# A change to a kernel

A Trainium2 kernel in Tile for eight cores. Each change is traced through the code before it is run; then its result is given, and at the end why.

## The inputs

From the reference program:

~~~python
kernel_name = 'mk_xattn_ffn_d1_seqx_r4_017173'
~~~

The reference program's inputs, by name, type and shape, before any split over the cores:

~~~text
x: bfloat16 [16, 256, 256]
ctx_1024: bfloat16 [16, 256, 256]
L0_xattn_Wi: bfloat16 [256, 256]
L0_xattn_bi: bfloat16 [256]
L0_xattn_Wg: bfloat16 [256, 256]
L0_xattn_bg: bfloat16 [256]
L0_xattn_A: bfloat16 [256, 256]
L0_xattn_Bm: bfloat16 [256, 256]
L0_xattn_Wo: bfloat16 [256, 256]
L0_xattn_bo: bfloat16 [256]
L0_xattn_decay: bfloat16 [1, 16, 1]
L0_ffn_w_gate: bfloat16 [1024, 256]
L0_ffn_w_up: bfloat16 [1024, 256]
L0_ffn_w_down: bfloat16 [256, 1024]
~~~

## The kernel

This version passes the check below.

~~~python
from concourse import bass, mybir
from concourse.masks import make_identity
F32 = mybir.dt.float32
BF16 = mybir.dt.bfloat16
I32 = mybir.dt.int32
ACT = mybir.ActivationFunctionType
ALU = mybir.AluOpType
AX = mybir.AxisListType
L = 4
K = 256 // L
NB = 2
NT = NB * K
PAD = 2
SWEEPS = 3
TOL = 2.0 ** -7
MAGIC = 1.5 * 2.0 ** 23
TMAGIC = 192.0
D = 256
INNER = 1024
GROUPS = [list(range(8))]
def input_shard_spec():
    ax = ("core_a", "core_b", "hbm")
    return {"x": (ax, None, None), "ctx_1024": (ax, None, None)}
def kernel(tc, ins, outs):
    nc = tc.nc
    v, s, g, t, sy = nc.vector, nc.scalar, nc.gpsimd, nc.tensor, nc.sync
    out = outs[0]
    with tc.sbuf_pool(name="const", bufs=1) as cp, tc.sbuf_pool(name="work", bufs=3) as wp, \
            tc.psum_pool(name="ps", bufs=2) as pp, tc.psum_pool(name="po", bufs=1) as pp1:
        def ps(tag, dtype=F32, n=512):
            pool = pp if tag in "TGU" else pp1
            return pool.tile([128, n], dtype, name="p" + tag, tag=tag)
        def col(n, nm, dt=F32):
            return cp.tile([128, n], dt, name=nm)
        def load(eng, nm, src, shape):
            z = cp.tile(shape, BF16, name=nm)
            eng.dma_start(out=z[:], in_=src)
            return z
        def row(eng, nm):
            return load(eng, "r" + nm, ins["L0_xattn_" + nm].rearrange("(o d) -> o d", o=1), [1, D])
        def mat(eng, nm):
            return load(eng, "n" + nm, ins["L0_xattn_" + nm].rearrange("(c p) i -> p c i", p=128), [128, 2, D])
        small = {}
        ctx = load(sy, "ctx", ins["ctx_1024"].rearrange("b (k j) d -> (b k) j d", j=L), [128, L, D])
        xt = load(s, "xt", ins["x"].rearrange("b (k j) d -> (b k) j d", j=L), [128, L, D])
        dec_row = load(sy, "dec_row", ins["L0_xattn_decay"].rearrange("a h c -> a (h c)"), [1, 16])
        small["Wi"] = mat(sy, "Wi")
        bi_row = row(sy, "bi")
        small["Wg"] = mat(sy, "Wg")
        bg_row = row(sy, "bg")
        small["Bm"] = mat(sy, "Bm")
        small["A"] = mat(sy, "A")
        wgate = load(sy, "wgate", ins["L0_ffn_w_gate"].rearrange("(c p) i -> p c i", p=128), [128, 8, D])
        wup = load(sy, "wup", ins["L0_ffn_w_up"].rearrange("(c p) i -> p c i", p=128), [128, 8, D])
        small["Wo"] = mat(sy, "Wo")
        bo_row = row(sy, "bo")
        wdown = load(sy, "wdown", ins["L0_ffn_w_down"].rearrange("(c p) i -> p c i", p=128), [128, 2, INNER])
        idb = col(128, "idb", BF16)
        make_identity(nc, idb[:])
        dummy = col(1, "dummy")
        v.memset(dummy[:], 0.0)
        s.activation(dummy[:], dummy[:], ACT.Silu)
        onesb = col(128, "onesb", BF16)
        v.memset(onesb[:], 1.0)
        ones_row = cp.tile([1, 256], BF16, name="ones_row")
        v.memset(ones_row[:], 1.0)
        onesf = col(1, "onesf")
        v.memset(onesf[:], 1.0)
        neghalf = col(L, "neghalf")
        v.memset(neghalf[:], -0.5)
        magicb = col(1, "magicb")
        v.memset(magicb[:], MAGIC)
        dec = col(2, "dec")
        dec_rep = cp.tile([1, D], BF16, name="dec_rep")
        idf = col(128, "idf")
        onesff = col(128, "onesff")
        kv = cp.tile([128, 2, NB, 256], F32, name="kv")
        rr = cp.tile([128, 2, NB, 256], F32, name="rr")
        st6 = cp.tile([128, L, 6], F32, name="st6")
        mv = cp.tile([128, L, 2], F32, name="mv")
        rs, nmr = col(L, "rs"), col(L, "nmr")
        bghalf = col(2, "bghalf")
        wT = {}
        wmean, wscl = col(3, "wmean"), col(3, "wscl")
        wguT = [cp.tile([128, 2, INNER], BF16, name="wguT%d" % i) for i in range(2)]
        wdT = cp.tile([128, 8, D], BF16, name="wdT")
        big = [(w, w[:].rearrange("p c i -> p (c i)")) for w in (wgate, wup, wdown)]
        xh = cp.tile([128, L, D], F32, name="xh")
        rrj = rr[:].rearrange("p h b (k j) -> p h j (b k)", j=L)
        GJ = 2
        NG = GJ * NT
        gate = [[cp.tile([128, GJ, 2, K], BF16, name="gate%d%d" % (q, b)) for b in range(NB)] for q in range(L // GJ)]
        cc = [[cp.tile([128, GJ, 2, K], BF16, name="cc%d%d" % (q, b)) for b in range(NB)] for q in range(L // GJ)]
        st = [[cp.tile([128, 2, K], BF16, name="st%d%d" % (j, b)) for b in range(NB)] for j in range(L - 1)]
        se = [[cp.tile([128, 2, PAD + K], BF16, name="se%d%d" % (j, b)) for b in range(NB)] for j in range(2)]
        def ctx_T(hf):
            cps = ps("T", BF16, 512)
            cps3 = cps[:].rearrange("p (j n) -> p j n", j=L)
            for j in range(L):
                t.transpose(cps3[:, j, :], ctx[:, j, hf * 128:(hf + 1) * 128], idb[:])
            s.activation(kv[:, hf].rearrange("p b (k j) -> p (b k) j", j=L),
                         cps3.rearrange("p j n -> p n j"), ACT.Square)
        def stats(q):
            h = slice(2 * q, 2 * q + 2)
            for i in range(2 * q, 2 * q + 2):
                v.bn_stats(st6[:, i, :], xt[:, i, :])
                v.bn_aggr(mv[:, i, :], st6[:, i, :])
            ve = col(2, "ve%d" % q)
            g.tensor_scalar(ve[:], mv[:, h, 1], 1e-5, None, op0=ALU.add)
            g.tensor_tensor(rs[:, h], ve[:], neghalf[:, 0:2], op=ALU.pow)
        def neg_mean(q):
            h = slice(2 * q, 2 * q + 2)
            v.scalar_tensor_tensor(nmr[:, h], mv[:, h, 0], -1.0, rs[:, h], op0=ALU.mult, op1=ALU.mult)
        def scan(hf):
            for b in range(NB):
                v.tensor_tensor_scan(rr[:, hf, b, :], dec[:, hf:hf + 1].to_broadcast([128, 256]), kv[:, hf, b, :], 0.0,
                                     op0=ALU.mult, op1=ALU.add)
        def small_T(nm):
            p = ps("T", BF16, 512)
            p3 = p[:].rearrange("p (i o) -> p i o", i=2)
            for oc in range(2):
                for ic in range(2):
                    t.transpose(p3[:, ic, oc * 128:(oc + 1) * 128], small[nm][:, oc, ic * 128:(ic + 1) * 128], idb[:])
            d = cp.tile([128, 2, D], BF16, name="t" + nm)
            s.copy(d[:], p3)
            wT[nm] = d
        def neg_half_A():
            d2 = cp.tile([128, 2, D], BF16, name="tAh")
            g.tensor_scalar(d2[:], wT["A"][:], -0.5, 0.0, op0=ALU.mult, op1=ALU.add)
            wT["Ah"] = d2
        wabs = [cp.tile([128, 2048], BF16, name="wabs%d" % i) for i in range(3)]
        wpart = col(3, "wpart")
        def prep_abs(i, q):
            sl = slice(q * 1024, (q + 1) * 1024)
            v.tensor_scalar(wabs[i][:, sl].bitcast(mybir.dt.uint16), big[i][1][:, sl].bitcast(mybir.dt.uint16), 0x7FFF,
                            None, op0=ALU.bitwise_and)
        def prep_sum(i):
            pw = ps("T")
            for q in range(16):
                t.matmul(pw[:, 0:1], wabs[i][:, q * 128:(q + 1) * 128], onesb[:, 0:1], start=(q == 0), stop=(q == 15))
            v.tensor_copy(wpart[:, i:i + 1], pw[:, 0:1])
        def prep_mean(i):
            pw = ps("T")
            t.matmul(pw[:, 0:1], onesff[:], wpart[:, i:i + 1], start=True, stop=True)
            v.tensor_scalar(wmean[:, i:i + 1], pw[:, 0:1], 1.0 / (D * INNER), 1e-5, op0=ALU.mult, op1=ALU.max)
            v.reciprocal(wscl[:, i:i + 1], wmean[:, i:i + 1])
        def prep_scale(i, q):
            sl = slice(q * 1024, (q + 1) * 1024)
            wf = big[i][1]
            g.tensor_scalar(wf[:, sl], wf[:, sl], wscl[:, i:i + 1], TMAGIC, op0=ALU.mult, op1=ALU.add)
        def prep_clip(i, q):
            sl = slice(q * 1024, (q + 1) * 1024)
            wf = big[i][1]
            v.tensor_scalar(wf[:, sl], wf[:, sl], TMAGIC - 1.0, TMAGIC + 1.0, op0=ALU.max, op1=ALU.min)
        def prep_T(i, q):
            w = big[i][0]
            p = ps("T", BF16, 512)
            if i < 2:
                oh, ic = q // 2, q % 2
                for c in range(4):
                    t.transpose(p[:, c * 128:(c + 1) * 128], w[:, oh * 4 + c, ic * 128:(ic + 1) * 128], idb[:])
                d = wguT[i][:, ic, oh * 512:(oh + 1) * 512]
            else:
                for c in range(2):
                    for oc in range(2):
                        t.transpose(p[:, c * 256 + oc * 128:c * 256 + (oc + 1) * 128],
                                    w[:, oc, (q * 2 + c) * 128:(q * 2 + c + 1) * 128], idb[:])
                d = wdT[:, q * 2:(q + 1) * 2, :].rearrange("p c o -> p (c o)")
            s.activation(d[:, 0:256], p[:, 0:256], ACT.Copy, bias=-TMAGIC)
            v.tensor_scalar(d[:, 256:512], p[:, 256:512], -TMAGIC, None, op0=ALU.add)
        def high(z):
            return z[:].rearrange("p h n -> p (h n)").bitcast(BF16).rearrange("p (h n e) -> p h n e", h=2, e=2)[:, :, :, 1]
        def group(q):
            def gt(nm, dt):
                return cp.tile([128, 2, NG], dt, name="%s%d" % (nm, q))
            def mm(p, w, part, start, stop):
                for m in range(2):
                    for k in range(2):
                        t.matmul(p[:, m * NG:(m + 1) * NG], wT[w][:, k, m * 128:(m + 1) * 128], part[:, k, :],
                                 start=start and m == 0 and k == 0, stop=stop and m == 1 and k == 1,
                                 skip_group_check=True)
            neg_mean(q)
            for j in range(q * GJ, (q + 1) * GJ):
                s.activation(xh[:, j, :], xt[:, j, :], ACT.Identity, bias=nmr[:, j:j + 1], scale=rs[:, j:j + 1])
            p = ps("G")
            p4 = p[:].rearrange("p (h j n) -> p h j n", h=2, j=GJ)
            for j in range(GJ):
                for hf in range(2):
                    t.transpose(p4[:, hf, j, :], xh[:, q * GJ + j, hf * 128:(hf + 1) * 128], idf[:])
            pi = ps("U")
            for m in range(2):
                t.matmul(pi[:, m * NG:(m + 1) * NG], bi_row[:, m * 128:(m + 1) * 128], ones_row[:, :NG],
                         start=(m == 0), stop=False, skip_group_check=True)
            yield
            ret, retl = gt("ret", F32), gt("retl", BF16)
            for hf in range(2):
                v.tensor_tensor(ret[:, hf].rearrange("p (j n) -> p j n", j=GJ), p4[:, hf],
                                rrj[:, hf, q * GJ:(q + 1) * GJ, :], op=ALU.mult)
            mm(pi, "Wi", high(ret), False, False)
            yield
            v.tensor_tensor(retl[:], ret[:], high(ret), op=ALU.subtract)
            mm(pi, "Wi", retl, False, True)
            inp, inpl = gt("inp", F32), gt("inpl", BF16)
            s.copy(inp[:], pi[:].rearrange("p (h n) -> p h n", h=2))
            yield
            ph = ps("G")
            mm(ph, "Wg", high(inp), True, False)
            pc = ps("OP"[q])
            mm(pc, "Bm", high(inp), True, False)
            v.tensor_tensor(inpl[:], inp[:], high(inp), op=ALU.subtract)
            mm(ph, "Wg", inpl, False, True)
            yield
            mm(pc, "Bm", inpl, False, False)
            th, uu, ul = gt("th", F32), gt("uu", F32), gt("ul", BF16)
            for m in range(2):
                s.activation(th[:, m], ph[:, m * NG:(m + 1) * NG], ACT.Tanh, bias=bghalf[:, m:m + 1], scale=0.5)
            v.scalar_tensor_tensor(uu[:], th[:], 1.0, inp[:], op0=ALU.subtract, op1=ALU.mult)
            mm(pc, "Ah", high(uu), False, False)
            yield
            v.tensor_tensor(ul[:], uu[:], high(uu), op=ALU.subtract)
            mm(pc, "Ah", ul, False, True)
            for b in range(NB):
                g.tensor_scalar(gate[q][b][:].rearrange("p j h k -> p h j k"),
                                th[:].rearrange("p h (j b k) -> p h j b k", j=GJ, b=NB)[:, :, :, b, :],
                                0.5, 0.5, op0=ALU.mult, op1=ALU.add)
            for b in range(NB):
                s.copy(cc[q][b][:].rearrange("p j h k -> p h j k"),
                       pc[:].rearrange("p (h j b k) -> p h j b k", h=2, j=GJ, b=NB)[:, :, :, b, :])
            yield
        ordered = {mybir.EngineType.PE, mybir.EngineType.DVE, mybir.EngineType.Activation, mybir.EngineType.Pool}
        with tc.manual_schedule(engines=ordered):
            pwarm = ps("G")
            for _ in range(22):
                t.matmul(pwarm[:, 0:128], onesb[:], onesb[:], start=True, stop=True)
            v.tensor_copy(idf[:], idb[:])
            v.memset(onesff[:], 1.0)
            ctx_T(0)
            ctx_T(1)
            stats(0)
            v.tensor_copy(dec_rep[:].rearrange("o (h r) -> o h r", h=16),
                          dec_row[:].unsqueeze(2).to_broadcast([1, 16, 16]))
            pdc = ps("O")
            for m in range(2):
                t.matmul(pdc[:, m:m + 1], dec_rep[:, m * 128:(m + 1) * 128], ones_row[:, 0:1], start=True, stop=True)
            stats(1)
            v.tensor_copy(dec[:], pdc[:, 0:2])
            scan(0)
            small_T("Wi")
            g0, g1 = group(0), group(1)
            next(g0)
            small_T("Wg")
            pb = ps("P")
            for m in range(2):
                t.matmul(pb[:, m:m + 1], bg_row[:, m * 128:(m + 1) * 128], ones_row[:, 0:1], start=True, stop=True)
            scan(1)
            next(g1)
            next(g0)
            small_T("Bm")
            prep_abs(0, 0)
            next(g1)
            small_T("A")
            neg_half_A()
            next(g0)
            next(g1)
            v.tensor_scalar(bghalf[:], pb[:, 0:2], 0.5, None, op0=ALU.mult)
            prep_abs(0, 1)
            next(g0)
            prep_sum(0)
            next(g1)
            prep_mean(0)
            prep_abs(1, 0)
            next(g0)
            prep_scale(0, 0)
            prep_abs(1, 1)
            next(g1)
            prep_sum(1)
            prep_mean(1)
            next(g0)
            prep_abs(2, 0)
            next(g1)
            prep_scale(0, 1)
        small_T("Wo")
        prep_clip(0, 0)
        prep_abs(2, 1)
        prep_sum(2)
        prep_mean(2)
        for z in se:
            for b in range(NB):
                g.memset(z[b][:, :, 0:PAD], 0.0)
        def step(b, j, prev, dst, first):
            p = ps("GU"[b], F32, 2 * K)
            p3 = p[:].rearrange("p (h k) -> p h k", h=2)
            t.matmul(p[:], idb[:], cc[j // GJ][b][:, j % GJ].rearrange("p h k -> p (h k)"), start=True, stop=first,
                     skip_group_check=True)
            if not first:
                x = wp.tile([128, 2, K], BF16, name="gs%d" % b)
                v.tensor_tensor(x[:], gate[j // GJ][b][:, j % GJ], prev, op=ALU.mult)
                for k in range(2):
                    for m in range(2):
                        t.matmul(p3[:, m, :], wT["A"][:, k, m * 128:(m + 1) * 128], x[:, k, :], start=False,
                                 stop=(k == 1 and m == 1), skip_group_check=True)
            s.activation(dst, p3, ACT.Tanh)
        def sweep(src, dst, first=False, between=None):
            for j in range(L):
                for b in range(NB):
                    prev = src[b][:, :, PAD - 1:PAD - 1 + K] if j == 0 else st[j - 1][b][:]
                    step(b, j, prev, dst[b][:, :, PAD:] if j == L - 1 else st[j][b][:], first and j == 0)
                if between:
                    between()
        def chain(*fs):
            return lambda: [f() for f in fs]
        def P(f, *a):
            return lambda: f(*a)
        pieces = [chain(P(prep_T, 0, 0), P(prep_clip, 0, 1), P(prep_scale, 1, 0)),
                  chain(P(prep_T, 0, 1), P(prep_scale, 1, 1)),
                  chain(P(prep_T, 0, 2), P(prep_clip, 1, 0)),
                  chain(P(prep_T, 0, 3), P(prep_scale, 2, 0)),
                  chain(P(prep_T, 1, 0), P(prep_clip, 1, 1), P(prep_scale, 2, 1)),
                  P(prep_T, 1, 1),
                  chain(P(prep_T, 1, 2), P(prep_clip, 2, 0)),
                  chain(P(prep_T, 1, 3), P(prep_clip, 2, 1)),
                  P(prep_T, 2, 0), P(prep_T, 2, 1), P(prep_T, 2, 2), P(prep_T, 2, 3)]
        def piece():
            if pieces:
                pieces.pop(0)()
        for m in range(SWEEPS):
            sweep(se[(m + 1) % 2], se[m % 2], m == 0, piece)
        last = se[(SWEEPS - 1) % 2]
        old = se[SWEEPS % 2]
        dd = cp.tile([128, NB, 2, K], F32, name="dd")
        for b in range(NB):
            v.tensor_tensor(dd[:, b], last[b][:, :, PAD:], old[b][:, :, PAD:], op=ALU.subtract)
        dmx, bad = col(1, "dmx"), col(1, "bad")
        v.tensor_reduce(dmx[:], dd[:].rearrange("p b h n -> p (b h n)"), axis=AX.X, op=ALU.max,
                        apply_absolute_value=True)
        v.tensor_scalar(bad[:], dmx[:], TOL, None, op0=ALU.is_gt)
        pf = ps("P")
        t.matmul(pf[0:1, 0:1], bad[:], onesf[:], start=True, stop=True)
        flag = cp.tile([1, 1], I32, name="flag")
        v.tensor_copy(flag[:], pf[0:1, 0:1])
        every = [cp.tile([128, 8, D], BF16, name="every%d" % j) for j in range(L)]
        mine = [cp.tile([128, D], BF16, name="mine%d" % j) for j in range(L)]
        keep = [{nm: cp.tile([128] + shape, dt, name="%s_%d" % (nm, j)) for nm, shape, dt in
                 (("x2", [D], F32), ("xqT", [2, 128], BF16), ("ag", [2], F32))} for j in range(L)]
        ov = out.rearrange("(r b) (k j) d -> (b k) r j d", r=8, j=L)
        def wt(shape, dt, nm):
            return wp.tile([128] + shape, dt, name=nm)
        def head(j):
            kp = keep[j]
            po = ps("O", F32, D)
            t.matmul(po[:], ones_row[:, 0:128], bo_row[:], start=True, stop=False, skip_group_check=True)
            t.matmul(po[:], idb[:], xt[:, j, :], start=False, stop=False, skip_group_check=True)
            for k in range(2):
                for b in range(NB):
                    sj = last[b][:, k, PAD:] if j == L - 1 else st[j][b][:, k, :]
                    t.matmul(po[b * K:(b + 1) * K, :], sj, wT["Wo"][:, k, :], start=False, stop=(k == 1),
                             skip_group_check=True)
            f6, fm = wt([6], F32, "f6"), wt([2], F32, "fm")
            v.bn_stats(f6[:], po[:])
            v.bn_aggr(fm[:], f6[:])
            s.copy(kp["x2"][:], po[:])
            fv, fr = wt([1], F32, "fv"), wt([1], F32, "fr")
            g.tensor_scalar(fv[:], fm[:, 1:2], 1e-5, None, op0=ALU.add)
            g.tensor_tensor(fr[:], fv[:], neghalf[:, 0:1], op=ALU.pow)
            xc, am = wt([D], F32, "xc"), wt([1], F32, "am")
            v.tensor_scalar(xc[:], po[:], fm[:, 0:1], None, op0=ALU.subtract)
            v.tensor_reduce(am[:], xc[:], axis=AX.X, op=ALU.max, apply_absolute_value=True)
            t1, sc = wt([1], F32, "t1"), wt([1], F32, "sc")
            v.tensor_scalar(t1[:], am[:], fr[:], 1e-5, op0=ALU.mult, op1=ALU.max)
            v.reciprocal(sc[:], t1[:])
            v.tensor_scalar(sc[:], sc[:], fr[:], 127.0, op0=ALU.mult, op1=ALU.mult)
            v.tensor_scalar(xc[:], xc[:], sc[:], MAGIC, op0=ALU.mult, op1=ALU.add)
            xq = wt([D], BF16, "xq")
            v.tensor_scalar(xq[:], xc[:], MAGIC + 127.0, MAGIC, op0=ALU.min, op1=ALU.subtract)
            g.tensor_scalar(kp["ag"][:], wmean[:, 0:2], t1[:], 1.0 / 127.0, op0=ALU.mult, op1=ALU.mult)
            pt = ps("T", BF16, 256)
            for k in range(2):
                t.transpose(pt[:, k * 128:(k + 1) * 128], xq[:, k * 128:(k + 1) * 128], idb[:])
            v.tensor_scalar(kp["xqT"][:].rearrange("p k n -> p (k n)"), pt[:], -128.0, None, op0=ALU.max)
        hid = [{} for _ in range(L)]
        def mid(j):
            kp = keep[j]
            sg, hh, hm = wt([INNER], F32, "sg"), wt([INNER], F32, "hh"), wt([2], F32, "hm")
            hid[j].update(hh=hh, hm=hm)
            for q in range(2):
                sl = slice(q * 512, (q + 1) * 512)
                pg, pu = ps("G"), ps("U")
                for k in range(2):
                    t.matmul(pg[:], kp["xqT"][:, k, :], wguT[0][:, k, sl], start=(k == 0), stop=(k == 1))
                for k in range(2):
                    t.matmul(pu[:], kp["xqT"][:, k, :], wguT[1][:, k, sl], start=(k == 0), stop=(k == 1))
                s.activation(sg[:, sl], pg[:], ACT.Silu, scale=kp["ag"][:, 0:1])
                v.tensor_tensor(hh[:, sl], sg[:, sl], pu[:], op=ALU.mult)
                v.tensor_reduce(hm[:, q:q + 1], hh[:, sl], axis=AX.X, op=ALU.max, apply_absolute_value=True)
        def tail(j):
            kp = keep[j]
            hh, hm = hid[j]["hh"], hid[j]["hm"]
            t2, hs, hd = wt([1], F32, "t2"), wt([1], F32, "hs"), wt([1], F32, "hd")
            v.tensor_tensor(t2[:], hm[:, 0:1], hm[:, 1:2], op=ALU.max)
            v.tensor_scalar(t2[:], t2[:], kp["ag"][:, 1:2], 1e-5, op0=ALU.mult, op1=ALU.max)
            v.reciprocal(hs[:], t2[:])
            v.tensor_scalar(hs[:], hs[:], kp["ag"][:, 1:2], 127.0, op0=ALU.mult, op1=ALU.mult)
            g.tensor_scalar(hd[:], t2[:], wmean[:, 2:3], 1.0 / 127.0, op0=ALU.mult, op1=ALU.mult)
            hq, hqT = wt([INNER], BF16, "hq"), wt([8, 128], BF16, "hqT")
            pd = ps("P", F32, D)
            for q in range(2):
                sl = slice(q * 512, (q + 1) * 512)
                s.activation(hh[:, sl], hh[:, sl], ACT.Identity, bias=magicb[:], scale=hs[:])
                g.tensor_scalar(hq[:, sl], hh[:, sl], 1.0, -MAGIC, op0=ALU.mult, op1=ALU.add)
                pq = ps("T", BF16, 512)
                for c in range(4):
                    t.transpose(pq[:, c * 128:(c + 1) * 128], hq[:, (q * 4 + c) * 128:(q * 4 + c + 1) * 128], idb[:])
                v.tensor_scalar(hqT[:, q * 4:(q + 1) * 4, :].rearrange("p c n -> p (c n)"), pq[:], 127.0, -128.0,
                                op0=ALU.min, op1=ALU.max)
                for c in range(q * 4, (q + 1) * 4):
                    t.matmul(pd[:], hqT[:, c, :], wdT[:, c, :], start=(c == 0), stop=(c == 7))
            v.scalar_tensor_tensor(mine[j][:], pd[:], hd[:], kp["x2"][:], op0=ALU.mult, op1=ALU.add)
        head(0)
        while pieces:
            piece()
        head(1)
        rv = nc.values_load(flag[0:1, 0:1], min_val=0, max_val=128)
        with tc.If(rv > 0):
            with tc.For_i(0, K, 1):
                sweep(last, last)
            head(0)
            head(1)
        with tc.collective(replica_groups=GROUPS, shared_outs=[e[:] for e in every], sems=L) as c:
            def send(j):
                inc = c.remote_dma_broadcast_einops(every[j][:], mine[j][:], remote_sem=c.sems[j],
                                                    repeat="R p f -> S p R f")
                c.wait_inc(c.sems[j], inc, acquire=[every[j][:]])
                (sy, s)[j % 2].dma_start(out=ov[:, :, j, :], in_=every[j][:])
            for j in range(L):
                mid(j)
                tail(j)
                send(j)
                if j + 2 < L:
                    head(j + 2)
~~~

## The check

Each version is built for the chip and then run in the instruction-level simulator with its race detector on. The run must end, and the outputs must be finite and agree with the reference within bounds. A version can fail by a data race, a semaphore race, a deadlock, NaN or inf, wrong values, a read of memory that it has not written, or a refusal by the build. The simulator fills memory that was never written with NaN and refuses most reads of bytes that still belong to an earlier tile. Tile gives a tile its slot at its first write; tiles of one tag take their slots in the order in which the code first writes them, while other ready work may be reordered; a deadlock over slots is found when the kernel is built.

## Change 1, to the kernel above

~~~diff
--- before.py
+++ after.py
@@ -21,15 +21,176 @@
 def input_shard_spec():
     ax = ("core_a", "core_b", "hbm")
     return {"x": (ax, None, None), "ctx_1024": (ax, None, None)}
+PE, DVE, ACTE, POOL, SP = "pe", "dve", "act", "pool", "sp"
+ENGINES = {mybir.EngineType.PE, mybir.EngineType.DVE, mybir.EngineType.Activation, mybir.EngineType.Pool}
+SAME = {PE: 0.0, DVE: 0.13, ACTE: 0.15, POOL: 0.12, SP: 0.0}
+CROSS = 0.17
+def _size(ap):
+    d = str(ap.dtype)
+    return 4 if "32" in d else 2 if "16" in d else 1
+def _region(ap):
+    pstride, pn = ap.ap[0]
+    pstride = max(pstride, 1)
+    p0, off = divmod(ap.offset, pstride)
+    if pn == 1 and len(ap.ap) > 1:
+        ext = sum((n - 1) * abs(st) for st, n in ap.ap[1:]) + 1
+    else:
+        ext = sum((n - 1) * abs(st) for st, n in ap.ap[1:]) + 1
+    z = _size(ap)
+    return ap.tensor.name, p0, p0 + pn, off * z, (off + ext) * z
+def _free(ap):
+    n = 1
+    for _, c in ap.ap[1:]:
+        n *= c
+    return n
+def _overlap(a, b):
+    return a[0] == b[0] and a[1] < b[2] and b[1] < a[2] and a[3] < b[4] and b[3] < a[4]
+class Plan:
+    def __init__(self, psum):
+        self.psum = psum
+        self.nodes = []
+        self.writes, self.reads = {}, {}
+        self.arrive = {}
+    def add(self, eng, dur, issue, reads, writes, boost=0.0):
+        i = len(self.nodes)
+        pred, start = {}, 0.0
+        def dep(j):
+            lat = SAME[eng] if self.nodes[j][0] == eng else CROSS
+            pred[j] = max(pred.get(j, 0.0), lat)
+        rr = [_region(a) for a in reads]
+        ww = [_region(a) for a in writes]
+        for r in rr:
+            start = max(start, self.arrive.get(r[0], 0.0))
+            for w, j in self.writes.get(r[0], ()):
+                if _overlap(r, w):
+                    dep(j)
+        for r in ww:
+            start = max(start, self.arrive.get(r[0], 0.0))
+            bank = eng == PE and r[0] in self.psum
+            for w, j in self.writes.get(r[0], ()):
+                if _overlap(r, w) or bank and self.nodes[j][0] == PE:
+                    dep(j)
+            for w, j in self.reads.get(r[0], ()):
+                if _overlap(r, w):
+                    dep(j)
+        for r in ww:
+            self.writes[r[0]] = [(w, j) for w, j in self.writes.get(r[0], ())
+                                 if not (r[1] <= w[1] and w[2] <= r[2] and r[3] <= w[3] and w[4] <= r[4])
+                                 or (eng == PE and r[0] in self.psum)][-24:]
+            self.reads[r[0]] = [(w, j) for w, j in self.reads.get(r[0], ())
+                                if not (r[1] <= w[1] and w[2] <= r[2] and r[3] <= w[3] and w[4] <= r[4])]
+            self.writes[r[0]].append((r, i))
+        for r in rr:
+            self.reads.setdefault(r[0], []).append((r, i))
+        self.nodes.append((eng, dur, issue, pred, start, boost))
+    def issue(self):
+        n = len(self.nodes)
+        succ = [[] for _ in range(n)]
+        for i, nd in enumerate(self.nodes):
+            for j, lat in nd[3].items():
+                succ[j].append((i, lat))
+        rank = [0.0] * n
+        for i in range(n - 1, -1, -1):
+            nd = self.nodes[i]
+            rank[i] = nd[1] + nd[5] + max([lat + rank[k] for k, lat in succ[i]], default=0.0)
+        left = [len(nd[3]) for nd in self.nodes]
+        ready = [nd[4] for nd in self.nodes]
+        avail = {e: [] for e in SAME}
+        for i in range(n):
+            if left[i] == 0:
+                avail[self.nodes[i][0]].append(i)
+        free = dict.fromkeys(SAME, 0.0)
+        order = []
+        while len(order) < n:
+            best = None
+            for e, c in avail.items():
+                if not c:
+                    continue
+                first = max(free[e], min(ready[i] for i in c))
+                pick = max((i for i in c if ready[i] <= first + 0.03), key=lambda i: (rank[i], -i))
+                at = max(first, ready[pick])
+                if best is None or at < best[0]:
+                    best = (at, e, pick)
+            at, e, i = best
+            avail[e].remove(i)
+            end = at + self.nodes[i][1]
+            free[e] = end
+            order.append(i)
+            for k, lat in succ[i]:
+                ready[k] = max(ready[k], end + lat)
+                left[k] -= 1
+                if left[k] == 0:
+                    avail[self.nodes[k][0]].append(k)
+        for i in order:
+            self.nodes[i][2]()
+def _cost(eng, op, out, ins, ptr):
+    n = _free(out)
+    f32 = any(_size(a) == 4 for a in ins + [out])
+    if eng == PE:
+        return 0.02 + n * 0.00048 * (2 if _size(ins[0]) == 4 and n > 1 else 1)
+    if eng == ACTE:
+        return 0.055 + n * 0.00083 + 0.045 * ptr
+    if eng == POOL:
+        if op == "tensor_tensor":
+            return 0.35 + 0.155 * n
+        return 0.15 + n * (0.00095 if n > 16 else 0.01)
+    if op == "tensor_reduce" or op == "bn_stats":
+        return 0.067 + _free(ins[0]) * 0.00105
+    if op == "tensor_tensor_scan":
+        return 0.067 + n * 0.00201
+    if op in ("tensor_scalar", "tensor_copy"):
+        r = 0.00104 / 4 if not f32 else 0.00104 / 2
+        return 0.067 + n * r + 0.06 * ptr
+    if op == "tensor_tensor" and not f32:
+        return 0.067 + n * 0.00052
+    return 0.067 + n * 0.00105
+class Rec:
+    def __init__(self, box, eng, name):
+        self.box, self.eng, self.name = box, eng, name
+    def __getattr__(self, op):
+        f = getattr(self.eng, op)
+        def call(*args, **kw):
+            plan = self.box[0]
+            if plan is None:
+                return f(*args, **kw)
+            aps = [a for a in list(args) + list(kw.values()) if hasattr(a, "tensor") and hasattr(a, "ap")]
+            out = kw.get("out", args[0] if args else None)
+            writes = [out] + ([kw["accum_out"]] if kw.get("accum_out") is not None else [])
+            reads = [a for a in aps if not any(a is w for w in writes)]
+            ptr = sum(1 for a in reads if _free(a) == 1 and _free(out) > 4)
+            plan.add(self.name, _cost(self.name, op, out, reads or [out], ptr), lambda: f(*args, **kw), reads, writes)
+        return call
 def kernel(tc, ins, outs):
     nc = tc.nc
-    v, s, g, t, sy = nc.vector, nc.scalar, nc.gpsimd, nc.tensor, nc.sync
+    box = [None]
+    v, s, g, t = (Rec(box, e, n) for e, n in ((nc.vector, DVE), (nc.scalar, ACTE), (nc.gpsimd, POOL), (nc.tensor, PE)))
+    sy = nc.sync
     out = outs[0]
-    with tc.sbuf_pool(name="const", bufs=1) as cp, tc.sbuf_pool(name="work", bufs=3) as wp, \
-            tc.psum_pool(name="ps", bufs=2) as pp, tc.psum_pool(name="po", bufs=1) as pp1:
+    with tc.sbuf_pool(name="const", bufs=1) as cp, tc.psum_pool(name="ps", bufs=1) as pp:
+        banks = [pp.tile([128, 512], F32, name="bank%d" % i, tag="bank%d" % i) for i in range(8)]
+        psum = {z[:].tensor.name for z in banks}
+        rings = {"T": [0, 1], "G": [2, 3], "U": [4, 5], "O": [6], "P": [7]}
         def ps(tag, dtype=F32, n=512):
-            pool = pp if tag in "TGU" else pp1
-            return pool.tile([128, n], dtype, name="p" + tag, tag=tag)
+            r = rings[tag]
+            r.append(r.pop(0))
+            z = banks[r[-1]][:]
+            return (z if dtype == F32 else z.bitcast(dtype))[:, 0:n]
+        slots = {}
+        def wt(shape, dt, nm, bufs=2):
+            ring = slots.setdefault(nm, [])
+            if len(ring) < bufs:
+                z = cp.tile([128] + shape, dt, name="%s_%d" % (nm, len(ring)))
+                ring.append(z)
+                return z
+            ring.append(ring.pop(0))
+            return ring[-1]
+        def start_plan(arrive={}):
+            box[0] = Plan(psum)
+            box[0].arrive = arrive
+        def end_plan():
+            plan, box[0] = box[0], None
+            with tc.manual_schedule(engines=ENGINES):
+                plan.issue()
         def col(n, nm, dt=F32):
             return cp.tile([128, n], dt, name=nm)
         def load(eng, nm, src, shape):
@@ -42,7 +203,7 @@
             return load(eng, "n" + nm, ins["L0_xattn_" + nm].rearrange("(c p) i -> p c i", p=128), [128, 2, D])
         small = {}
         ctx = load(sy, "ctx", ins["ctx_1024"].rearrange("b (k j) d -> (b k) j d", j=L), [128, L, D])
-        xt = load(s, "xt", ins["x"].rearrange("b (k j) d -> (b k) j d", j=L), [128, L, D])
+        xt = load(nc.scalar, "xt", ins["x"].rearrange("b (k j) d -> (b k) j d", j=L), [128, L, D])
         dec_row = load(sy, "dec_row", ins["L0_xattn_decay"].rearrange("a h c -> a (h c)"), [1, 16])
         small["Wi"] = mat(sy, "Wi")
         bi_row = row(sy, "bi")
@@ -227,63 +388,60 @@
                 s.copy(cc[q][b][:].rearrange("p j h k -> p h j k"),
                        pc[:].rearrange("p (h j b k) -> p h j b k", h=2, j=GJ, b=NB)[:, :, :, b, :])
             yield
-        ordered = {mybir.EngineType.PE, mybir.EngineType.DVE, mybir.EngineType.Activation, mybir.EngineType.Pool}
-        with tc.manual_schedule(engines=ordered):
-            pwarm = ps("G")
-            for _ in range(22):
-                t.matmul(pwarm[:, 0:128], onesb[:], onesb[:], start=True, stop=True)
-            v.tensor_copy(idf[:], idb[:])
-            v.memset(onesff[:], 1.0)
-            ctx_T(0)
-            ctx_T(1)
-            stats(0)
-            v.tensor_copy(dec_rep[:].rearrange("o (h r) -> o h r", h=16),
-                          dec_row[:].unsqueeze(2).to_broadcast([1, 16, 16]))
-            pdc = ps("O")
-            for m in range(2):
-                t.matmul(pdc[:, m:m + 1], dec_rep[:, m * 128:(m + 1) * 128], ones_row[:, 0:1], start=True, stop=True)
-            stats(1)
-            v.tensor_copy(dec[:], pdc[:, 0:2])
-            scan(0)
-            small_T("Wi")
-            g0, g1 = group(0), group(1)
-            next(g0)
-            small_T("Wg")
-            pb = ps("P")
-            for m in range(2):
-                t.matmul(pb[:, m:m + 1], bg_row[:, m * 128:(m + 1) * 128], ones_row[:, 0:1], start=True, stop=True)
-            scan(1)
-            next(g1)
-            next(g0)
-            small_T("Bm")
-            prep_abs(0, 0)
-            next(g1)
-            small_T("A")
-            neg_half_A()
-            next(g0)
-            next(g1)
-            v.tensor_scalar(bghalf[:], pb[:, 0:2], 0.5, None, op0=ALU.mult)
-            prep_abs(0, 1)
-            next(g0)
-            prep_sum(0)
-            next(g1)
-            prep_mean(0)
-            prep_abs(1, 0)
-            next(g0)
-            prep_scale(0, 0)
-            prep_abs(1, 1)
-            next(g1)
-            prep_sum(1)
-            prep_mean(1)
-            next(g0)
-            prep_abs(2, 0)
-            next(g1)
-            prep_scale(0, 1)
+        start_plan({z[:].tensor.name: at for z, at in (
+            (ctx, 2.7), (xt, 3.4), (dec_row, 4.0), (small["Wi"], 4.0), (bi_row, 5.0), (small["Wg"], 5.2), (bg_row, 6.0),
+            (small["Bm"], 6.4), (small["A"], 7.0), (wgate, 9.0), (wup, 10.6), (small["Wo"], 11.0), (bo_row, 11.0),
+            (wdown, 12.6))})
+        v.memset(onesff[:], 1.0)
+        pwarm = ps("G")
+        for _ in range(22):
+            t.matmul(pwarm[:, 0:128], onesb[:], onesb[:], start=True, stop=True)
+        v.tensor_copy(idf[:], idb[:])
+        ctx_T(0)
+        ctx_T(1)
+        stats(0)
+        stats(1)
+        v.tensor_copy(dec_rep[:].rearrange("o (h r) -> o h r", h=16),
+                      dec_row[:].unsqueeze(2).to_broadcast([1, 16, 16]))
+        pdc = ps("O")
+        for m in range(2):
+            t.matmul(pdc[:, m:m + 1], dec_rep[:, m * 128:(m + 1) * 128], ones_row[:, 0:1], start=True, stop=True)
+        v.tensor_copy(dec[:], pdc[:, 0:2])
+        small_T("Wi")
+        small_T("Wg")
+        pb = ps("P")
+        for m in range(2):
+            t.matmul(pb[:, m:m + 1], bg_row[:, m * 128:(m + 1) * 128], ones_row[:, 0:1], start=True, stop=True)
+        v.tensor_scalar(bghalf[:], pb[:, 0:2], 0.5, None, op0=ALU.mult)
+        small_T("Bm")
+        small_T("A")
+        neg_half_A()
+        scan(0)
+        scan(1)
+        g0, g1 = group(0), group(1)
+        for z in (g0, g1):
+            next(z)
+        def prep_a(i):
+            prep_abs(i, 0)
+            prep_abs(i, 1)
+            prep_sum(i)
+            prep_mean(i)
+            prep_scale(i, 0)
+            prep_scale(i, 1)
+            prep_clip(i, 0)
+            prep_clip(i, 1)
+        for z in (g0, g1):
+            next(z)
+            next(z)
+        prep_a(0)
+        for z in (g0, g1):
+            next(z)
+        prep_a(1)
+        for _ in range(2):
+            for z in (g0, g1):
+                next(z)
         small_T("Wo")
-        prep_clip(0, 0)
-        prep_abs(2, 1)
-        prep_sum(2)
-        prep_mean(2)
+        prep_a(2)
         for z in se:
             for b in range(NB):
                 g.memset(z[b][:, :, 0:PAD], 0.0)
@@ -293,7 +451,7 @@
             t.matmul(p[:], idb[:], cc[j // GJ][b][:, j % GJ].rearrange("p h k -> p (h k)"), start=True, stop=first,
                      skip_group_check=True)
             if not first:
-                x = wp.tile([128, 2, K], BF16, name="gs%d" % b)
+                x = wt([2, K], BF16, "gs%d" % b)
                 v.tensor_tensor(x[:], gate[j // GJ][b][:, j % GJ], prev, op=ALU.mult)
                 for k in range(2):
                     for m in range(2):
@@ -307,22 +465,10 @@
                     step(b, j, prev, dst[b][:, :, PAD:] if j == L - 1 else st[j][b][:], first and j == 0)
                 if between:
                     between()
-        def chain(*fs):
-            return lambda: [f() for f in fs]
-        def P(f, *a):
-            return lambda: f(*a)
-        pieces = [chain(P(prep_T, 0, 0), P(prep_clip, 0, 1), P(prep_scale, 1, 0)),
-                  chain(P(prep_T, 0, 1), P(prep_scale, 1, 1)),
-                  chain(P(prep_T, 0, 2), P(prep_clip, 1, 0)),
-                  chain(P(prep_T, 0, 3), P(prep_scale, 2, 0)),
-                  chain(P(prep_T, 1, 0), P(prep_clip, 1, 1), P(prep_scale, 2, 1)),
-                  P(prep_T, 1, 1),
-                  chain(P(prep_T, 1, 2), P(prep_clip, 2, 0)),
-                  chain(P(prep_T, 1, 3), P(prep_clip, 2, 1)),
-                  P(prep_T, 2, 0), P(prep_T, 2, 1), P(prep_T, 2, 2), P(prep_T, 2, 3)]
+        pieces = [(i, q) for i in range(3) for q in range(4)]
         def piece():
             if pieces:
-                pieces.pop(0)()
+                prep_T(*pieces.pop(0))
         for m in range(SWEEPS):
             sweep(se[(m + 1) % 2], se[m % 2], m == 0, piece)
         last = se[(SWEEPS - 1) % 2]
@@ -343,8 +489,6 @@
         keep = [{nm: cp.tile([128] + shape, dt, name="%s_%d" % (nm, j)) for nm, shape, dt in
                  (("x2", [D], F32), ("xqT", [2, 128], BF16), ("ag", [2], F32))} for j in range(L)]
         ov = out.rearrange("(r b) (k j) d -> (b k) r j d", r=8, j=L)
-        def wt(shape, dt, nm):
-            return wp.tile([128] + shape, dt, name=nm)
         def head(j):
             kp = keep[j]
             po = ps("O", F32, D)
@@ -363,13 +507,15 @@
             g.tensor_scalar(fv[:], fm[:, 1:2], 1e-5, None, op0=ALU.add)
             g.tensor_tensor(fr[:], fv[:], neghalf[:, 0:1], op=ALU.pow)
             xc, am = wt([D], F32, "xc"), wt([1], F32, "am")
-            v.tensor_scalar(xc[:], po[:], fm[:, 0:1], None, op0=ALU.subtract)
+            nm = wt([1], F32, "nm")
+            g.tensor_scalar(nm[:], fm[:, 0:1], -1.0, 0.0, op0=ALU.mult, op1=ALU.add)
+            s.activation(xc[:], po[:], ACT.Identity, bias=nm[:])
             v.tensor_reduce(am[:], xc[:], axis=AX.X, op=ALU.max, apply_absolute_value=True)
             t1, sc = wt([1], F32, "t1"), wt([1], F32, "sc")
             v.tensor_scalar(t1[:], am[:], fr[:], 1e-5, op0=ALU.mult, op1=ALU.max)
             v.reciprocal(sc[:], t1[:])
             v.tensor_scalar(sc[:], sc[:], fr[:], 127.0, op0=ALU.mult, op1=ALU.mult)
-            v.tensor_scalar(xc[:], xc[:], sc[:], MAGIC, op0=ALU.mult, op1=ALU.add)
+            s.activation(xc[:], xc[:], ACT.Identity, bias=magicb[:], scale=sc[:])
             xq = wt([D], BF16, "xq")
             v.tensor_scalar(xq[:], xc[:], MAGIC + 127.0, MAGIC, op0=ALU.min, op1=ALU.subtract)
             g.tensor_scalar(kp["ag"][:], wmean[:, 0:2], t1[:], 1.0 / 127.0, op0=ALU.mult, op1=ALU.mult)
@@ -415,25 +561,35 @@
                 for c in range(q * 4, (q + 1) * 4):
                     t.matmul(pd[:], hqT[:, c, :], wdT[:, c, :], start=(c == 0), stop=(c == 7))
             v.scalar_tensor_tensor(mine[j][:], pd[:], hd[:], kp["x2"][:], op0=ALU.mult, op1=ALU.add)
-        head(0)
+        EARLY = 3
         while pieces:
             piece()
-        head(1)
+        for j in range(EARLY):
+            head(j)
+        mid(0)
+        end_plan()
         rv = nc.values_load(flag[0:1, 0:1], min_val=0, max_val=128)
         with tc.If(rv > 0):
             with tc.For_i(0, K, 1):
                 sweep(last, last)
-            head(0)
-            head(1)
+            for j in range(EARLY):
+                head(j)
+            mid(0)
         with tc.collective(replica_groups=GROUPS, shared_outs=[e[:] for e in every], sems=L) as c:
             def send(j):
-                inc = c.remote_dma_broadcast_einops(every[j][:], mine[j][:], remote_sem=c.sems[j],
-                                                    repeat="R p f -> S p R f")
-                c.wait_inc(c.sems[j], inc, acquire=[every[j][:]])
-                (sy, s)[j % 2].dma_start(out=ov[:, :, j, :], in_=every[j][:])
-            for j in range(L):
+                def go():
+                    inc = c.remote_dma_broadcast_einops(every[j][:], mine[j][:], remote_sem=c.sems[j],
+                                                        repeat="R p f -> S p R f")
+                    c.wait_inc(c.sems[j], inc, acquire=[every[j][:]])
+                    sy.dma_start(out=ov[:, :, j, :], in_=every[j][:])
+                box[0].add(POOL, 0.4, go, [mine[j][:]], [every[j][:]], boost=20.0 - 2.0 * j)
+            start_plan()
+            tail(0)
+            send(0)
+            for j in range(1, L):
+                if j == L - 1:
+                    head(j)
                 mid(j)
                 tail(j)
                 send(j)
-                if j + 2 < L:
-                    head(j + 2)
+            end_plan()
~~~

### Trace

1. The hunks, in order.
 - New `Plan`, `_region`, `_cost` and `Rec`: calls on `v`, `s`, `g`, `t` are recorded while `box[0]` holds a plan, then issued by priority.
 - `ps` hands out views of eight fixed banks through `rings`: T 0,1; G 2,3; U 4,5; O 6; P 7.
 - `wt` becomes a ring of two permanent tiles per name in `slots`, in place of the three-buffer `work` pool.
 - `xt` loads through `nc.scalar`.
 - The hand schedule becomes `start_plan` plus program-order code; `gs0`/`gs1` move to `wt`; pieces reduce to `prep_T`.
 - `head` moves two elementwise steps to ScalarE and adds `nm`.
 - Before the branch: `head(0..2)`, `mid(0)`, `end_plan()`. Inside `tc.If`: the sweeps, `head(0..2)`, `mid(0)` again.
 - Collective: a second plan with `send` as a recorded Pool node, `tail(0)`, then j = 1..3.

2. Does `Plan` lose an ordering that Tile then cannot restore? Tile sees calls in issue order, so each RAW, WAR and WAW must be an edge. `add` takes RAW from `self.writes`, WAW from the same, and WAR from `self.reads`, by name and byte interval. `_region` spans the whole extent of a strided AP, which can only add edges. A write removes an older entry only when it covers it, and the covering write itself depended on that entry. `[-24:]` could drop a live write, but SBUF tensors here keep few: `wguT` gets 4 x 2 = 8, `st6` 4, `mv` 4. In a bank every PE write depends on the earlier kept PE writes, so a dropped matmul still lies behind a later one in the chain. The 22 warm-up matmuls write one region in bank 2. Closed for plain APs. Whether a bitcast AP keeps its tensor name is not printed.

3. Can an accumulation group lose its bits? The Trainium skill's PSUM page says a first matmul clears bits over the whole bank for the quadrants written. PE writes of one bank stay in recorded order, so the question is whether the ring hands out a bank still awaiting a recorded read. G: `pwarm` bank 2, `g0` p bank 3, `g1` p bank 2. Two further `next` calls on each record the reads of `p4` and `pi` (banks 4 and 5). Only then does `ph` take bank 3 for `g0` and 2 for `g1`. `pc` takes 6 and 7, after `dec` read `pdc` and `bghalf` read `pb`. The final two rounds consume `ph` and `pc`. The nexts number 1 + 2 + 1 + 2 = 6, equal to the yields. Sweep steps then use G and U with the tanh read recorded at once. `po`, `pd` and `pf` are each read before their bank's next use. Closed.

4. Are the new operands legal? In `head`, `g.tensor_scalar(nm[:], fm[:, 0:1], -1.0, 0.0, ...)` is SBUF to SBUF on Pool. `s.activation(xc[:], po[:], ACT.Identity, bias=nm[:])` reads PSUM on ScalarE, which that engine may do. The second activation uses `magicb` and `sc`, both [128, 1]; `magicb` was set before the plan. `scale=sc` gives x*sc + MAGIC, the same affine step. Nothing here breaks a rule.

5. Pool order in `send`: could cores wait on each other in a cycle? The plan is built from constants, so all cores get one issue order. `go` reads `mine[j]`, and its node depends on the write of `mine[j]`. `wait_inc` follows the core's own broadcast. Each `every[j]` and `c.sems[j]` has its own index. No cycle appears in these lines; the engine that carries `wait_inc` is not printed.

6. `wt` ring reuse within straight code: with two slots, is a tile overwritten before its last recorded read? `gs0`: the multiply writes, four matmuls read, and two steps later the slot returns; WAR edges by name hold. `xc`, `sc` and `xq` live only inside one `head`. That closes for tiles that stay within a function. `hh` and `hm` do not: `mid` allocates them and `tail` uses them.

7. Hand run of `hh` and `hm`. In plan 1, `mid(0)` calls `wt([INNER], F32, "hh")` with an empty ring, creates `hh_0`, likewise `hm_0`; `hid[0].update(hh=hh, hm=hm)` stores them. `end_plan` issues the writes to `hh_0` and `hm_0`. Next, Python traces the `If` body whatever the runtime value. Its `mid(0)` calls `wt` again; `len(ring) < bufs` is 1 < 2, so it creates new tiles `hh_1` and `hm_1`. `hid[0].update` replaces the stored pair. After the `If`, `tail(0)` takes `hh, hm = hid[0]["hh"], hid[0]["hm"]`, which are `hh_1` and `hm_1`.

8. Who writes `hh_1` and `hm_1` before that read? Only the instructions under `tc.If(rv > 0)`. `keep[0]` survives the same pattern, since `keep` has one fixed set of tiles per j and both paths write it. `mid(1)` gets the third call, which rotates the ring and returns `hh_0`, so it does not fill `hh_1` either. `mid(2)` takes `hh_1`, but it is recorded after `tail(0)` read it, and a WAR edge keeps it after. So with the branch not taken, `tail(0)` reads two tiles never written.

9. Is the branch taken? `rv` is the count of partitions whose largest change between sweeps 2 and 3 exceeds `TOL` = 2^-7. The fallback of K = 64 further sweeps is a safety path, and three sweeps are the designed case, so `rv` = 0 is expected. The data that settle it are not printed. If any core had `rv` = 0 the fault still stands on that core.

10. What does the read yield? `hh_1` and `hm_1` are in a one-buffer pool under their own names, so no earlier tile wrote there, and unwritten memory holds NaN. The build sees a write earlier in the traced program and has no reason to refuse. At run time `v.tensor_tensor(t2[:], hm[:, 0:1], hm[:, 1:2], op=ALU.max)` takes NaN in, and `s.activation(hh[:, sl], hh[:, sl], ACT.Identity, ...)` carries NaN on towards `hq`. Clamps might hide NaN afterwards, but NaN is already met on the way.

11. Remaining places. `head(0..2)` in the `If` rewrites `keep` and is safe. `head(3)` follows in plan 2. The change replaces three `work` buffers by two, so `wt` space shrinks.

12. Weighing: the certain fault on the normal path is `tail(0)` reading the `If`-only slot. It is an unwritten read by cause, and shows as NaN by the simulator's fill, so E ranks first with G close behind. The bitcast name question is only possible. Forecast: NaN in core 0's first tail and likewise on every core whose branch is skipped.

Verdict before the run: it produces NaN or inf (chance of passing: 5 in 100).

### Result

The version read memory that it had not written, or went out of bounds.

~~~text
concourse.bass_interp.WorkerFailure: Worker process crashed during simulation: 1 (exit code 1), 2 (exit code 1), 3 (exit code 1), 4 (exit code 1), 5 (exit code 1), 6 (exit code 1), 7 (exit code 1), 8 (exit code 1)
Worker 1 raised RuntimeError: Attempt to read data for sbuf tensor hm_1_1015 (id: 141) accessed memory that's uninitialized
(The other workers' errors are in this exception's `raised`, and on stderr.)
~~~

## Trying a fix

Steps 7 and 8 found it: `hm_1`, named in worker 1's message as uninitialized, is the tile that only the branch's `mid(0)` writes and `tail(0)` reads; workers 1 to 8 crash. The repair must give both calls one pair, covering `hh_1` too.

~~~diff
--- before.py
+++ after.py
@@ -527,6 +527,7 @@
         def mid(j):
             kp = keep[j]
-            sg, hh, hm = wt([INNER], F32, "sg"), wt([INNER], F32, "hh"), wt([2], F32, "hm")
-            hid[j].update(hh=hh, hm=hm)
+            if not hid[j]:
+                hid[j].update(hh=wt([INNER], F32, "hh"), hm=wt([2], F32, "hm"))
+            sg, hh, hm = wt([INNER], F32, "sg"), hid[j]["hh"], hid[j]["hm"]
             for q in range(2):
                 sl = slice(q * 512, (q + 1) * 512)
~~~

Both `mid(0)` calls now write `hh_0` and `hm_0`, so `tail(0)` reads written bytes whether or not the branch runs. `mid(1)` takes slot 1, `mid(2)` slot 0 after `tail(0)` was recorded, `mid(3)` slot 1 after `tail(1)`. No tile is added, so the space total stays. The remaining risk is a fault that the crash hid: the order of sends in the second plan, a race, or rounding in `head`. Chance of passing: 85 in 100.

The patched version passed the check.

The run confirms that one pair of tiles per `j` cures the fault; the patched version was not run on a chip. The change is kept whole. Only the branch's `mid(0)` loses its separate pair and now rewrites the first, which the branch follows anyway. The printed code shows no other place to mend. The try's "only the branch's `mid(0)` writes" holds only up to `tail(0)`: in the failing version `mid(2)` later wrote that slot too.

## Why change 1 failed

The rule, from the code: a Python handle rebound while an `If` body is traced stays rebound on both paths. Before the change, `mid(0)` stood only after the branch, directly before `tail(0)`.

A chip would be harmed when the branch is skipped: by the code, `tail(0)` would take whatever those SBUF bytes held, not the result of `mid(0)` (not run).

The trace in hindsight. The cause was reached, but the form of the failure was forecast wrongly. Steps 7 and 8 decided it, and the passing run of the patched version bears them out.

Step 10 is false in "takes NaN in", in "carries NaN on" and in "NaN is already met on the way": the read itself was refused, "accessed memory that's uninitialized". Step 12 is false in "shows as NaN by the simulator's fill" and in "NaN in core 0's first tail", for the same reason. So is the verdict, "it produces NaN or inf".

Step 9 left the branch open, since the data are not printed; the message settles that worker 1 skipped it. The other seven workers also crashed, but their errors are not shown. Step 5 left open the engine that carries `wait_inc`; by default it executes nothing and holds none. Recounts hold: 6 yields, banks 2 to 7, K = 64.

To carry over. When a change calls a helper both before and inside a runtime `If`, and the helper can take a different tile at each call, as from a rotating ring, check which tile the Python handle names after the body is traced, and whether the path that skips the body wrote that tile.
